# A change to a kernel

A Trainium2 kernel in raw Bass. Each change is traced through the code before it is run; then its result is given, and at the end why.

## The inputs

From the reference program:

~~~python
kernel_name = 'mk_xattn_ffn_d2_seqx_r4_760c85'
~~~

The reference program's inputs, by name, type and shape:

~~~text
x: float32 [16, 256, 256]
ctx_1024: float32 [16, 256, 256]
L0_xattn_Wq: float32 [256, 256]
L0_xattn_Wkv: float32 [32, 256]
L0_xattn_Wc: float32 [256, 256]
L0_ffn_Wr: float32 [8, 256]
L0_ffn_W1: float32 [8, 256, 1024]
L0_ffn_b1: float32 [8, 1024]
L0_ffn_W2: float32 [8, 1024, 256]
L0_ffn_b2: float32 [8, 256]
L1_xattn_ln_gamma: float32 [256]
L1_xattn_ln_beta: float32 [256]
L1_xattn_w_q: float32 [256, 1024]
L1_xattn_w_kv: float32 [256, 2048]
L1_xattn_w_out: float32 [1024, 256]
L1_xattn_b_out: float32 [256]
L1_xattn_gate: float32 [1]
L1_ffn_Wc: float32 [256, 32, 4]
L1_ffn_bc: float32 [32, 4]
L1_ffn_W1: float32 [32, 4, 256, 32]
L1_ffn_b1: float32 [32, 4, 32]
L1_ffn_W2: float32 [32, 4, 256, 32]
L1_ffn_b2: float32 [32, 4, 256]
~~~

## The kernel

This version passes the check below. Parts that the changes do not touch are left out, as marked.

~~~python
from collections import deque
import numpy as np
import concourse.bass as bass
from concourse import mybir
NCONST = 976
TF = 256
NTF = 39
NR = 6
FFN_AT = 60 * 1024
KV_AT = 95 * 1024
WKV_AT = 123 * 1024
W2ROW = 2048 + 256 + 8
U = 128
# ... lines 14 to 17 left out
    def wait_ge(self, sem, n):
        if n > self.passed.get(id(sem), 0):
            self.passed[id(sem)] = n
            self.e.wait_ge(sem, n)
class Chain:
    def __init__(self, sem, w):
        self.sem, self.w, self.n = sem, w, 0
# ... lines 25 to 31 left out
        self.nc, self.at = nc, at
# ... lines 33 to 37 left out
def schedule(ins, outs, late):
    seq = [s for _, s in ins(0)]
    pend = deque()
    def pieces(n, at):
        while n > 0 and pend and at >= pend[0][0]:
            seq.append(pend.popleft()[1])
            n -= 1
    for i in range(U + 4):
        if i < U:
            if i % 8 == 0:
                pieces(len(pend), i)
                if i // 8 + 1 < 16:
                    pend.extend(ins(i // 8 + 1))
            seq.append(("s", i))
        if 1 <= i <= U:
            seq.append(("g", i - 1))
        n = -(-len(pend) // (8 - i % 8))
        pieces(n // 3 + (n % 3 > 0), i)
        if i < U:
            seq.append(("e", i))
        if 3 <= i <= U + 2:
            seq.append(("t", i - 3))
        pieces(n // 3 + (n % 3 > 1), i)
        if i >= 4:
            seq.append(("pv", i - 4))
            if (i - 4) % 8 == 7:
                for s in reversed(outs((i - 4) // 8)):
                    pend.insert(min(len(pend), late), (0, s))
        pieces(n // 3, i)
    pieces(len(pend), i)
    return seq
def build(nc, A, OUT):
# ... lines 70 to 75 left out
    AX = mybir.AxisListType
    def sem(name):
        return nc.alloc_semaphore(name)
    base = nc.sbuf_base if isinstance(nc.sbuf_base, int) else nc.sbuf_base()
    keep = Arena(nc, (base + 31) // 32 * 32)
    PS = [nc.alloc_psum_tensor(f"ps{i}", [128, 512], fp32) for i in range(8)]
    xs = nc.dram_tensor("xs_scratch", (NTF * TF, 256), fp32).ap()
    ys = nc.dram_tensor("ys_scratch", (NTF * TF, 256), fp32).ap()
    qd = [nc.dram_tensor(f"q_scratch{i}", (2, 256, 256), fp32).ap() for i in range(2)]
    ctd = nc.dram_tensor("ctx_scratch", (16, 2, 128, 512), fp32).ap()
    kd = nc.dram_tensor("k_scratch", (16, 128, 2048), fp32).ap()
    vd = nc.dram_tensor("v_scratch", (16, 128, 2048), fp32).ap()
    rpd = nc.dram_tensor("rp_scratch", (128, 128, 256), fp32).ap()
# ... lines 89 to 95 stand in the diff
    MV = keep("MV", [128, 32, 2], fp32)
    MV2 = keep("MV2", [128, 32, 2], fp32)
# ... lines 98 to 101 left out
    SLI = keep("SLI", [128, 2, 32], i32)
    WIX = keep("WIX", [128, NTF + 1], i32)
    base1 = keep.at
    x_v = A["x"].rearrange("(t p) d -> p t d", p=128)
    o_v = OUT.rearrange("(t p) d -> p t d", p=128)
    PAIRS = ((0, 0), (0, 1), (1, 0))
    SB, TB, OB = (0, 1, 2), (3, 4), 5
    def flat(z):
        return z.rearrange("p a b -> p (a b)")
    def mbank(n):
        return PS[(7, 6)[n % 2]]
# ... lines 113 to 149 left out
    class Attn:
# ... lines 151 to 162 left out
        def max_dve(self, e, w, u):
            for x in range(2):
                n = 2 * u + x
                w.wait_ge(self.s_sc, n + 1)
                w.wait_ge(self.s_ex, 2 * (u - 4) + 2)
                e.tensor_reduce(self.NM[:, u % 4, 2 * x:2 * x + 2], PS[SB[n % 3]][:, :].rearrange("p (h j) -> p h j", h=2),
                                AX.X, ALU.max, negate=True).then_inc(self.s_mx, 1)
        def exp_act(self, e, w, u):
            for x in range(2):
                n = 2 * u + x
                w.wait_ge(self.s_mx, n + 1)
                w.wait_ge(self.s_tr, 2 * (u - 4) + 2)
                w.wait_ge(self.s_rc, u - 3)
                for y in range(2):
                    c = 2 * x + y
                    i = e.activation(self.P[u % 4][:, c, :], PS[SB[n % 3]][:, y * 256:y * 256 + 256], ACT.Exp,
                                     bias=self.NM[:, u % 4, c:c + 1], accum_out=self.SM[:, u % 4, c:c + 1])
                i.then_inc(self.s_ex, 1)
        def recip_dve(self, e, w, u):
            w.wait_ge(self.s_ex, 2 * u + 2)
            w.wait_ge(self.s_pn, u - 3)
            e.reciprocal(self.RS[:, u % 4, :], self.SM[:, u % 4, :]).then_inc(self.s_rc, 1)
        def norm_pool(self, e, w, u):
            w.wait_ge(self.s_rc, u + 1)
            w.wait_ge(self.s_ex, 2 * u + 2)
            p = self.P[u % 4][:, :, :]
            e.tensor_tensor(p, p, self.RS[:, u % 4, :].unsqueeze(2).to_broadcast([128, 4, 256]), ALU.mult).then_inc(self.s_pn, 1)
        def turn_pe(self, e, w, u):
            for h in range(2):
                w.wait_ge(self.s_pn, u + 1)
                w.wait_ge(self.s_tv, 2 * u + h - 1)
                for jt in range(2):
                    for lt in range(2):
                        c0 = jt * 256 + lt * 128
                        c = 2 * lt + h if self.heads_last else 2 * h + lt
                        i = e.transpose(PS[TB[h]][:, c0:c0 + 128], self.P[u % 4][:, c, jt * 128:jt * 128 + 128], ident)
                i.then_inc(self.s_tr, 1)
        def turn_act(self, e, w, u, pv_before):
            for h in range(2):
                w.wait_ge(self.s_tr, 2 * u + h + 1)
                w.wait_ge(self.s_pv, pv_before)
                e.activation(self.PT[u % 4][h][:, :], PS[TB[h]][:, :], ACT.Copy).then_inc(self.s_tv, 1)
# ... lines 205 to 230 stand in the diff
    W1K = [mem_w(f"W1K{i}", [128, 2, 2048], f32r) for i in range(2)]
    ctx_v = A["ctxT"].rearrange("(c p) n -> p c n", c=2)
    xs_z = xs.rearrange("(n p) d -> p n d", p=128)
# ... lines 234 to 251 stand in the diff
            stat0["o", s[1]] = len(stat0)
# ... lines 253 to 293 stand in the diff
                w.wait_ge(free, before)
                for cc in range(2):
                    for lt in range(2):
# ... lines 297 to 305 stand in the diff
                        i = e.matmul(M[:, ec * 256:ec * 256 + 256], WQ[:, cc, ec * 128:ec * 128 + 128], XNT[:, cc, :],
                                     start=(cc == 0), stop=(cc == 1))
                i.then_inc(s_qm, 1)
            elif step == "kv":
                w.wait_ge(d_ct[k], 16 * (b // 2 + 1))
                w.wait_ge(free, before)
                for jt in range(2):
                    for cc in range(2):
                        i = e.matmul(M[:, jt * 144:jt * 144 + 144], CT[k][:, cc, jt * 128:jt * 128 + 128], WKV[:, cc, :],
# ... lines 315 to 322 stand in the diff
                        i = e.matmul(M[:, lt * 256:lt * 256 + 256], QT[:, ec, lt * 128:lt * 128 + 128], CT[k][:, ec, :],
                                     start=(ec == 0), stop=(ec == 1))
                i.then_inc(s_am, 1)
            elif step == "oh":
                w.wait_ge(s_oh, b + 1)
                w.wait_ge(free, before)
                for jt in range(2):
                    for mt in range(2):
# ... lines 331 to 339 stand in the diff
                for mt in range(2):
                    for jt in range(2):
# ... lines 342 to 373 stand in the diff
                for lt in range(2):
                    i = normal(e, XN[:, lt, :], X[:, 2 * b + lt, :], 2 * b + lt, MV, RSTD)
                i.then_inc(s_xn, 1)
                if b % 4 == 2 and b < 12:
# ... lines 378 to 400 stand in the diff
                    i = e.max(MX[:, lt, :], M[:, lt * 256:lt * 256 + 256])
# ... lines 402 to 405 left out
                i.then_inc(free, 1)
                w.wait_ge(free, before + 1)
                e.tensor_copy(MIF[:, :], MI[:, :, 0]).then_inc(s_ix, 1)
                w.wait_ge(s_ix, 2 * b + 2)
                w.wait_ge(s_ohm, b)
# ... lines 411 to 433 stand in the diff
                e.tensor_tensor(xv, xv, M[:, :], ALU.add).then_inc(free, 1)
# ... lines 435 to 455 stand in the diff
            elif step == "kv":
                at = split_at[b]
                w.wait_ge(d_ct[k], 16 * (b // 2 + 1))
                w.wait_ge(d_cd[k], 32 * (b // 2))
                e.tensor_copy(CHL[k][0][:, :], flat(CT[k][:, :, :])).then_inc(s_spl, 1)
                w.wait_ge(s_spl, at + 1)
                e.tensor_tensor(CHL[k][1][:, :], flat(CT[k][:, :, :]), CHL[k][0][:, :].bitcast(fp32), ALU.subtract).then_inc(s_spl, 1)
                if 2 <= b < 10:
                    ws, hi, lo = (flat(z[:, :, :])[:, 512 * (b - 2):512 * (b - 1)] for z in (WS, *W1K))
                    w.wait_ge(d_ws_wr_wc1, 16)
                    e.tensor_copy(hi, ws).then_inc(s_spl, 1)
                    w.wait_ge(s_spl, at + 3)
                    e.tensor_tensor(lo, ws, hi.bitcast(fp32), ALU.subtract).then_inc(s_spl, 1)
    def sp_l0(e, w):
        e.dma_start(CST[:, :], A["cst"]).then_inc(d_cst, 16)
        e.dma_start(X[:, 0:8, :], x_v[:, 0:8, :]).then_inc(d_x_wf2[0], 16)
        e.dma_start(WQ[:, :, :], A["wq0"]).then_inc(d_w0_w1, 16)
        e.dma_start(WKV[:, :, :], A["wkv0"]).then_inc(d_w0_w1, 16)
# ... lines 474 to 491 stand in the diff
                    e.dma_start(ctd[b, j], CHL[k][j][:, :].bitcast(fp32)).then_inc(d_cd[k], 16)
                if b == 1:
                    e.dma_start(WS[:, :, :], A["w1kv"]).then_inc(d_ws_wr_wc1, 16)
                if b < 3:
                    e.dma_start(X[:, 8 * b + 8:8 * b + 16, :], x_v[:, 8 * b + 8:8 * b + 16, :]).then_inc(d_x_wf2[b + 1], 16)
                else:
                    m = NTF * TF // 128 // 13
                    w.wait_ge(s_ms, 1)
                    w.wait_ge(d_zero, 16 * (b - 3))
                    e.dma_start(xs_z[:, m * (b - 3):m * (b - 2), :], ZERO[:, :].unsqueeze(1).to_broadcast([128, m, 256])).then_inc(d_zero, 16)
            elif step == "am" and b + 2 < 16:
                w.wait_ge(s_am, b + 1)
                w.wait_ge(s_spl, split_at[b] + 2)
# ... lines 505 to 508 left out
    mem = Arena(nc, base1)
# ... lines 510 to 521 left out
    mem = Arena(nc, base1 + FFN_AT)
# ... lines 523 to 528 left out
    CHR = [mem_k(f"CHR{i}", [128, 2, 512], f32r) for i in range(3)]
# ... lines 530 to 536 stand in the diff
    s_nf, s_rt, s_rx, s_rl = sem("xnf"), sem("xnfT"), sem("xt2"), sem("logits")
    s_chain, s_lg, s_le, s_c, s_cum = sem("route"), sem("logit_max"), sem("logit_exp"), sem("chosen"), sem("counts")
    s_wix, s_sli, s_kvm, s_kve = sem("wix"), sem("sli"), sem("kvmm"), sem("kvs")
    KVB = (2, 3, 4, 5, 7)
# ... lines 541 to 546 left out
    def kv_pe(e, w, b):
        w.wait_ge(d_kc[b % 3], 16 * (b // 3 + 1))
        c = [CHR[b % 3][:, j, :].rearrange("p (a b) -> p a b", a=2) for j in range(2)]
        for n in range(8):
            t = 8 * b + n
            M = PS[KVB[t % 5]]
# ... lines 553 to 560 left out
            else:
                jt, c0 = (n - 4) // 2, 1024 + n % 2 * 512
# ... lines 563 to 567 left out
    def pe_route(e, w):
# ... lines 569 to 590 left out
        e.matmul(PS[1][:, 0:256], ones, flat(v3("C")), start=True, stop=True).then_inc(s_cum, 1)
        for b in range(3, 16):
            kv_pe(e, w, b)
    def act_route(e, w):
        for b in range(16):
            w.wait_ge(s_rt, b + 1)
            w.wait_ge(s_rl, b - 1)
            e.activation(flat(XT2[b % 2][:, :, :]), PS[b % 2][:, :], ACT.Copy).then_inc(s_rx, 1)
        w.wait_ge(s_lg, 1)
# ... lines 600 to 606 stand in the diff
        for b in range(3):
            e.dma_start(CHR[b][:, :, :].bitcast(fp32), ctd[b].rearrange("x p c -> p x c")).then_inc(d_kc[b], 16)
        for b in range(16):
            for n in range(8):
# ... lines 611 to 622 stand in the diff
            for t in (2 * b, 2 * b + 1):
                i = normal(e, XNF[:, t, :], X[:, t, :], t, MV, RSTD)
# ... lines 625 to 627 left out
        e.tensor_copy(flat(v3("L")), PS[6][:, 0:256]).then_inc(s_chain, c.up())
        c.hold()
        e.tensor_reduce(r32["mx"][:, :], v3("L"), AX.X, ALU.max).then_inc(s_chain, c.up())
        c.hold()
        e.tensor_tensor(v3("L"), v3("L"), b8("mx"), ALU.subtract).then_inc(s_lg, 1)
        w.wait_ge(s_le, 1)
        e.tensor_reduce(r32["s"][:, :], v3("E"), AX.X, ALU.add).then_inc(s_chain, c.up())
        c.hold()
        e.reciprocal(r32["s"][:, :], r32["s"][:, :]).then_inc(s_chain, c.up())
        c.hold()
        e.tensor_tensor(v3("P"), v3("E"), b8("s"), ALU.mult).then_inc(s_chain, c.up())
        for k, oh in ((0, "O1"), (1, "O2")):
# ... lines 640 to 656 left out
        e.tensor_copy(flat(v3("T")), PS[1][:, 0:256]).then_inc(s_chain, c.up())
# ... lines 658 to 695 left out
        for k, oh in ((0, "O1"), (1, "O2")):
# ... lines 697 to 703 left out
    def load_we1(e, i):
        e.indirect_dma_start(out=WE1[i % 2][:, :], out_offset=None, in_=A["we1"][:, :],
                             in_offset=bass.IndirectOffsetOnAxis(ap=WIX[:, i:i + 1], axis=0)).then_inc(d_we1[i % 2], 16)
    def load_we2(e, i):
        e.indirect_dma_start(out=WE2[i % 2][:, :], out_offset=None, in_=A["we2"][:, :],
                             in_offset=bass.IndirectOffsetOnAxis(ap=WIX[:, i:i + 1], axis=0)).then_inc(d_we2[i % 2], 16)
# ... lines 710 to 725 left out
    mem = Arena(nc, base1)
# ... lines 727 to 877 left out
    mem = Arena(nc, base1)
# ... lines 879 to 891 left out
    mem.at = attn_at
    V1 = [mem(f"V1{i}", [128, 2, 1024], fp32) for i in range(2)]
    OT1 = [[mem(f"OT1{i}{j}", [128, 8, 256], f32r) for j in range(2)] for i in range(2)]
    TMP1 = mem("TMP1", [128, 256], fp32)
# ... lines 896 to 902 stand in the diff
    s_qm1, s_qh, s_kh, s_kl = sem("qmm1"), sem("q1_hi"), sem("k1_hi"), sem("k1_lo")
# ... lines 904 to 922 left out
    def pe_l1(e, w):
        for s in seq1:
            step, n = s[0], s[1]
            if step in ("p1b", "q", "o"):
                M, free, before = m1(s)
            if step == "s":
                b, p = n // 8, n % 8
                _, ready, at = m1(("q", b, p // 2))
# ... lines 931 to 971 left out
            elif step == "o":
                lt = s[2]
                w.wait_ge(s_wl, 4)
                w.wait_ge(a1.s_ot, 2 * (8 * n + 8))
                w.wait_ge(free, before)
# ... lines 977 to 981 left out
    def dve_l1(e, w):
# ... lines 983 to 989 stand in the diff
            w.wait_ge(s_ca, 4 * b + 4)
            stats_dve(e, w, stat1["a", b], 2 * b, 2, MV, RSTD, lambda t: X[:, t, :])
# ... lines 992 to 1001 left out
        for i in range(2):
            for n in range(2):
                scale = 1.0 if i else 0.125
# ... lines 1005 to 1007 left out
        for s in seq1:
            step, n = s[0], s[1]
            if step in ("p1b", "q", "o"):
                M, free, before = m1(s)
# ... lines 1012 to 1061 left out
    def act_l1(e, w):
# ... lines 1063 to 1069 left out
        for s in seq1:
# ... lines 1071 to 1075 left out
            elif step == "q":
                M, _, _ = m1(s)
                w.wait_ge(s_qm1, 4 * n + s[2] + 1)
                w.wait_ge(a1.s_sc, keys_read(n, s[2]))
                e.activation(flat(Q1[0][:, 2 * s[2]:2 * s[2] + 2, :]), M[:, :], ACT.Copy).then_inc(s_qh, 1)
            elif step == "kk":
                w.wait_ge(d_kl, 16 * (n + 1))
                w.wait_ge(a1.s_sc, keys_read(n, s[2]))
                e.activation(flat(K1[0][:, 2 * s[2]:2 * s[2] + 2, :]), KS[:, 512 * s[2]:512 * s[2] + 512], ACT.Copy).then_inc(s_kh, 1)
    def pool_l1(e, w):
        def c_gather(b):
            w.wait_ge(s_ca, 4 * b)
# ... lines 1088 to 1094 stand in the diff
        newton_pool(e, w, stat1["m", 0], 0, 2, RSTD2)
        for s in seq1:
# ... lines 1097 to 1131 left out
    mem = Arena(nc, base1)
    PMT = mem("PMT", [128, 4096], fp32)
# ... lines 1134 to 1203 left out
    def dve_perm(e, w):
# ... lines 1205 to 1215 left out
        for n in range(19):
# ... lines 1217 to 1234 left out
            if 0 <= b < 16:
                lv = LT3[:, :].rearrange("p (n t) -> p n t", t=32)
                pv = PMT[:, b * 256:b * 256 + 256].rearrange("p (n t) -> p n t", t=32)
# ... lines 1238 to 1264 left out
    def pool_perm(e, w):
        for b in range(16):
# ... lines 1267 to 1271 left out
            e.tensor_tensor(lo, x, hi.bitcast(fp32), ALU.subtract).then_inc(s_x3p, 1)
    def sp_perm(e, w):
        e.dma_start(WC1[:, :, :], A["wc1"]).then_inc(d_ws_wr_wc1, 16)
        e.dma_start(BC1[:, :], A["bc1"]).then_inc(d_ws_wr_wc1, 16)
        e.dma_start(B1[:, :], A["b1_1"]).then_inc(d_wf1, 16)
        e.dma_start(B2[:, :], A["b2_1"]).then_inc(d_wf1, 16)
        e.dma_start(WF1[:, :, :, :], A["wf1"]).then_inc(d_wf1, 16)
    mem = mem_b
    WF2 = mem("WF2", [128, 32, 256], fp32)
    IM = [mem(f"IM{i}", [128, 4, 128], fp32) for i in range(2)]
# ... lines 1282 to 1290 stand in the diff
            k = q % 2
            w.wait_ge(s_im, q + 1)
            w.wait_ge(d_x_wf2[q // 8], 32)
            for p in range(2):
                w.wait_ge((s_e0, s_e1)[p], q - 1)
                for j in range(2):
                    m = e.matmul(PS[2 * k + p][:, j * 256:j * 256 + 256], IM[k][:, 2 * p + j, :], WF2[:, q, :], start=True, stop=True)
                m.then_inc(s_fm, 1)
# ... lines 1299 to 1313 left out
    def dve_down(e, w):
        def inner(q):
            if q < 32:
                w.wait_ge(s_fm, 2 * (q - 1))
                e.tensor_tensor(IM[q % 2][:, :, :], INT[:, q, :].unsqueeze(1).to_broadcast([128, 4, 128]),
                                gmask.unsqueeze(2).to_broadcast([128, 4, 128]), ALU.mult).then_inc(s_im, 1)
        inner(0)
# ... lines 1321 to 1354 stand in the diff
            w = Waits(e)
# ... lines 1356 to 1367 left out
        def _(e):
# ... lines 1369 to 1381 left out
        def _(e):
# ... lines 1383 to 1395 left out
        def _(e):
# ... lines 1397 to 1408 left out
        def _(e):
# ... lines 1410 to 1421 left out
def constants():
    c = np.zeros((128, NCONST), np.float32)
    p = np.arange(128)
    c[:, 0:128] = np.eye(128)
# ... lines 1426 to 1432 stand in the diff
    c[:, 712] = p
    c[:, 713:717] = p[:, None] // 32 == np.arange(4)
    c[:, 720:976] = np.tile(np.linspace(0.0, 1e-6, 32, dtype=np.float32), 8)
    return c
def layout(i):
    def half(w):
# ... lines 1439 to 1447 stand in the diff
    we2[:, :, 2304:2312] = f["L0_ffn_b1"].reshape(8, 8, 128).transpose(0, 2, 1)
    return {
        "x": f["x"].reshape(4096, 256),
        "ctxT": np.ascontiguousarray(f["ctx_1024"].reshape(4096, 256).T),
# ... lines 1452 to 1458 stand in the diff
        "w1q": half(f["L1_xattn_w_q"]),
        "w1kv": half(f["L1_xattn_w_kv"]),
        "w1o": np.ascontiguousarray(f["L1_xattn_w_out"].reshape(8, 128, 256).transpose(1, 0, 2)),
# ... lines 1462 to 1483 left out
~~~

## The check

Each version is built for the chip and then run in the instruction-level simulator with its race detector on. The run must end, and the outputs must be finite and agree with the reference within bounds. A version can fail by a data race, a semaphore race, a deadlock, NaN or inf, wrong values, a read of memory that it has not written, or a refusal by the build. The simulator fills memory that was never written with NaN and refuses most reads of bytes that still belong to an earlier tile.

## Change 1, to the kernel above

~~~diff
--- before.py
+++ after.py
@@ -89,7 +89,8 @@
     X = keep("X", [128, 32, 256], fp32)
     CST = keep("CST", [128, NCONST], fp32)
     ident, ustrict, ones = CST[:, 0:128], CST[:, 128:256], CST[:, 256:384]
-    iota256, mask2, erev = CST[:, 384:640], CST[:, 640:642], CST[:, 648:656]
+    iota256, erev = CST[:, 384:640], CST[:, 648:656]
+    keymul, keyadd = CST[:, 640:641], CST[:, 641:642]
     k256, tidx, pidx, tie = CST[:, 656:672], CST[:, 672:672 + NTF], CST[:, 712:713], CST[:, 720:976]
     gmask = CST[:, 713:717]
     ST = keep("ST", [128, 32, 6], fp32)
@@ -205,26 +206,31 @@
     mem = Arena(nc, base1)
     WQ = mem("WQ", [128, 2, 256], fp32)
     WKV = mem("WKV", [128, 2, 144], fp32)
-    WC = mem("WC", [128, 4, 256], fp32)
+    WC = mem("WC", [128, 2, 256], fp32)
     CT = [mem(f"CT{i}", [128, 2, 256], fp32) for i in range(2)]
     XN = mem("XNa", [128, 2, 256], fp32)
     XNT = mem("XNTa", [128, 2, 256], fp32)
     QT = mem("QT", [128, 2, 256], fp32)
     QH = mem("QH", [128, 2, 256], f32r)
     QL = mem("QL", [128, 2, 256], f32r)
-    QS = [mem(f"QS{i}", [128, 8, 256], f32r) for i in range(2)]
+    QS = [mem(f"QS{i}", [128, 8, 256], f32r) for i in range(3)]
     CKV = mem("CKV", [128, 2, 144], fp32)
     MX = mem("MX", [128, 2, 8], fp32)
     MI = mem("MI", [128, 2, 8], u32)
     MIF = mem("MIF", [128, 2], fp32)
     OH = mem("OH", [128, 2, 256], fp32)
     OHT = mem("OHT", [128, 2, 256], fp32)
-    MKB = [mem(f"MKB{i}", [128, 2, 256], f32r) for i in range(2)]
-    MVV = [mem(f"MVV{i}", [128, 2, 32], fp32) for i in range(2)]
+    MKS = [mem(f"MKS{i}", [128, 256], f32r) for i in range(3)]
+    MVV = [mem(f"MVV{i}", [128, 2, 32], fp32) for i in range(3)]
+    NM0 = [mem(f"NM0{i}", [128, 2, 16], fp32) for i in range(2)]
+    NMT = mem("NMT", [16, 256], f32r)
+    PT0 = [[mem(f"PT0{i}{j}", [128, 512], fp32) for j in range(2)] for i in range(4)]
     OT = [mem(f"OT{i}", [128, 4, 256], fp32) for i in range(2)]
+    RS0 = mem("RS0", [128, 2, 16], fp32)
+    ON = mem("ON", [128, 2, 256], fp32)
+    ONT = mem("ONT", [128, 2, 256], fp32)
     ZERO = mem("ZERO", [128, 256], fp32)
     CHL = [[mem(f"CHL{i}{j}", [128, 512], f32r) for j in range(2)] for i in range(2)]
-    a0 = Attn(0, mem, True)
     mem_w = Arena(nc, base1 + WKV_AT - 16 * 1024)
     assert mem.at <= mem_w.at
     WS = mem_w("WS", [128, 2, 2048], fp32)
@@ -234,18 +240,42 @@
     d_cst, d_w0_w1, d_ws_wr_wc1, d_zero = sem("d_cst"), sem("d_w0_w1"), sem("d_ws_wr_wc1"), sem("d_zero")
     d_x_wf2 = [sem(f"d_x_wf2{i}") for i in range(4)]
     d_ct = [sem(f"d_ct{i}") for i in range(2)]
-    d_qw = sem("d_qw")
-    d_qs = [sem(f"d_qs{i}") for i in range(2)]
+    d_qw, d_nm = sem("d_qw"), sem("d_nm")
+    d_qs = [sem(f"d_qs{i}") for i in range(3)]
     d_cd = [sem(f"d_cd{i}") for i in range(2)]
-    s_xn, s_xt, s_qm, s_q = sem("xn0"), sem("xnt0"), sem("qmm0"), sem("qhl0")
+    s_xn, s_xt, s_qm, s_qh0, s_ql0 = sem("xn0"), sem("xnt0"), sem("qmm0"), sem("q_hi"), sem("q_lo")
     s_cm, s_am, s_ix, s_oh, s_ohm, s_gm = (sem(n) for n in ("ckvmm", "argmm", "argix", "onehot", "onehotT", "memmm"))
-    s_mh, s_wo, s_spl, s_ms = sem("mkhi"), sem("outmm0"), sem("ctxsplit"), sem("memsets")
-    seq0 = schedule(lambda b: [(0, (p, b)) for p in ("x", "xt", "q", "kv", "am", "oh", "mk")], lambda b: [("o", b)], 1)
-    use0, stat0, nsplit = {}, {("ln", 0): 0}, 0
-    split_at = {}
+    s_mh, s_mv, s_wo, s_spl, s_ms = sem("keys0"), sem("mvv0"), sem("outmm0"), sem("ctxsplit"), sem("memsets")
+    s_sc0, s_mx0, s_nt, s_nx = sem("score0"), sem("rowmax0"), sem("maxT"), sem("maxT_out")
+    s_st0, s_ex0, s_pv0, s_ot0 = sem("scoreT0"), sem("exp0"), sem("pv0"), sem("ot0")
+    s_otm, s_rs0, s_onm = sem("otT"), sem("recip0"), sem("onT")
+    s_m0 = [sem(f"mbank0{i}") for i in range(2)]
+    LAG = 11
+    def steps_l0():
+        pre = ("xt", "q", "kv", "am", "oh", "mk")
+        seq = [("x", 0)] + [(p, 0) for p in pre] + [("x", 1)]
+        for i in range(U + LAG + 6):
+            b, j = i // 8, i % 8
+            if i < U:
+                seq.append(("s", i))
+            if 0 <= i - LAG < U:
+                seq.append(("st", i - LAG))
+            v = i - LAG - 1
+            if 0 <= v < U and v % 2:
+                seq.append(("pv", v))
+            todo = {0: [("nm", b - 1), ("xt", b + 1)], 1: [("q", b + 1)], 2: [("kv", b + 1), ("am", b + 1)], 4: [("ot", b - 2), ("oh", b + 1)],
+                    5: [("on", b - 2), ("mk", b + 1)], 6: [("o", b - 2)], 7: [("x", b + 2)]}
+            seq.extend(s for s in todo.get(j, []) if 0 <= s[1] < 16)
+        return seq
+    seq0 = steps_l0()
+    use0, stat0, split_at = {}, {("ln", 0): 0}, {}
+    nsplit = 0
     for s in seq0:
-        if s[0] in ("xt", "q", "kv", "am", "oh", "mk", "o"):
+        if s[0] in ("nm", "xt", "q", "kv", "am", "oh", "mk", "on", "o"):
             use0[s] = len(use0)
+        if s[0] == "ot":
+            for lt in range(2):
+                use0["ot", s[1], lt] = len(use0)
         if s[0] == "x" and s[1] % 4 == 2 and s[1] < 12:
             stat0["ln", s[1] // 4 + 1] = len(stat0)
         if s[0] == "o":
@@ -253,41 +283,57 @@
         if s[0] == "kv":
             split_at[s[1]] = nsplit
             nsplit += 2 if not 2 <= s[1] < 10 else 4
-    NSPLIT = nsplit
     def m0(s):
         n = use0[s]
-        return mbank(n), a0.s_m[n % 2], n // 2
+        return mbank(n), s_m0[n % 2], n // 2
+    def heads_of(z):
+        return z.rearrange("p (h d) -> p h d", d=32)
     def pe_l0(e, w):
+        def copied(s):
+            _, ready, at = m0(s)
+            w.wait_ge(ready, at + 1)
         for s in seq0:
             step, n = s
             b, k = n, n % 2
-            if step in ("xt", "q", "kv", "am", "oh", "mk", "o"):
+            if s in use0:
                 M, free, before = m0(s)
             if step == "s":
-                u = n
-                b, p = u // 8, u % 8
-                k = b % 2
-                w.wait_ge(d_qs[k], 64 * (b // 2 + 1))
-                _, ready, at = m0(("mk", b))
-                w.wait_ge(ready, at + 1)
-                for x in range(2):
-                    i = 2 * u + x
-                    w.wait_ge(a0.s_ex, i - 2)
-                    e.matmul(PS[SB[i % 3]][:, :], QS[k][:, p, x * 128:x * 128 + 128], flat(MKB[k][:, :, :]),
-                             start=True, stop=True).then_inc(a0.s_sc, 1)
-            elif step == "t":
-                a0.turn_pe(e, w, n)
-            elif step == "pv" and n % 2:
-                u = n
-                b = u // 8
-                w.wait_ge(a0.s_tv, 2 * u + 2)
-                w.wait_ge(a0.s_ot, u // 2)
+                b, p = n // 8, n % 8
+                w.wait_ge(d_qs[b % 3], 96 * (b // 3 + 1))
+                w.wait_ge(s_mh, 3 * b + 3)
+                w.wait_ge(s_mx0, 2 * n - 1)
+                for lt in range(2):
+                    for h in range(2):
+                        i = e.matmul(PS[SB[(2 * n + h) % 3]][:, lt * 256:lt * 256 + 256],
+                                     QS[b % 3][64 * h:64 * h + 48, p, lt * 128:lt * 128 + 128], MKS[b % 3][64 * h:64 * h + 48, :],
+                                     start=True, stop=True)
+                        if lt == 1:
+                            i.then_inc(s_sc0, 1)
+            elif step == "st":
+                b, p = n // 8, n % 8
+                w.wait_ge(d_nm, 32 * b + 32)
+                w.wait_ge(s_ex0, 2 * n)
+                for jt in range(2):
+                    for h in range(2):
+                        i = e.matmul(PS[TB[h]][:, jt * 256:jt * 256 + 256], MKS[b % 3][64 * h:64 * h + 49, jt * 128:jt * 128 + 128],
+                                     QS[b % 3][64 * h:64 * h + 49, p, :], start=True, stop=True)
+                i.then_inc(s_st0, 1)
+            elif step == "pv":
+                b, g = n // 8, n // 2
+                w.wait_ge(s_ex0, 2 * n + 2)
+                w.wait_ge(s_mv, b + 1)
+                w.wait_ge(s_ot0, g - 1)
                 for jt in range(2):
                     for h in range(4):
-                        i = e.matmul(PS[OB][32 * h:32 * h + 32, 0:256], MVV[b % 2][:, jt, :],
-                                     a0.PT[(u - 1 + h // 2) % 4][h % 2][:, jt * 256:jt * 256 + 256],
-                                     start=(jt == 0), stop=(jt == 1))
-                i.then_inc(a0.s_pv, 1)
+                        i = e.matmul(PS[OB][32 * h:32 * h + 32, g % 2 * 256:g % 2 * 256 + 256], MVV[b % 3][:, jt, :],
+                                     PT0[(n - 1 + h // 2) % 4][h % 2][:, jt * 256:jt * 256 + 256], start=(jt == 0), stop=(jt == 1))
+                i.then_inc(s_pv0, 1)
+            elif step == "nm":
+                w.wait_ge(s_mx0, 16 * b + 16)
+                w.wait_ge(free, before)
+                for lt in range(2):
+                    i = e.transpose(M[0:16, lt * 128:lt * 128 + 128], NM0[k][:, lt, :], ident)
+                i.then_inc(s_nt, 1)
             elif step == "xt":
                 w.wait_ge(d_cst, 16)
                 w.wait_ge(s_xn, b + 1)
@@ -297,9 +343,8 @@
                         i = e.transpose(M[:, cc * 256 + lt * 128:cc * 256 + lt * 128 + 128], XN[:, lt, cc * 128:cc * 128 + 128], ident)
                 i.then_inc(s_xt, 1)
             elif step == "q":
-                _, ready, at = m0(("xt", b))
                 w.wait_ge(d_w0_w1, 48)
-                w.wait_ge(ready, at + 1)
+                copied(("xt", b))
                 w.wait_ge(free, before)
                 for ec in range(2):
                     for cc in range(2):
@@ -315,8 +360,7 @@
                                      start=(cc == 0), stop=(cc == 1))
                 i.then_inc(s_cm, 1)
             elif step == "am":
-                _, ready, at = m0(("q", b))
-                w.wait_ge(ready, at + 1)
+                copied(("q", b))
                 w.wait_ge(free, before)
                 for lt in range(2):
                     for ec in range(2):
@@ -331,9 +375,8 @@
                         i = e.transpose(M[:, jt * 256 + mt * 128:jt * 256 + mt * 128 + 128], OH[:, mt, jt * 128:jt * 128 + 128], ident)
                 i.then_inc(s_ohm, 1)
             elif step == "mk":
-                for of in ("oh", "kv"):
-                    _, ready, at = m0((of, b))
-                    w.wait_ge(ready, at + 1)
+                copied(("oh", b))
+                copied(("kv", b))
                 w.wait_ge(free, before)
                 for jt in range(2):
                     e.matmul(M[:, 0:256], CKV[:, jt, 0:128], OHT[:, jt, :], start=(jt == 0), stop=(jt == 1))
@@ -342,32 +385,46 @@
                         i = e.matmul(M[:, 256 + mt * 16:272 + mt * 16], OHT[:, jt, mt * 128:mt * 128 + 128],
                                      CKV[:, jt, 128:144], start=(jt == 0), stop=(jt == 1))
                 i.then_inc(s_gm, 1)
+            elif step == "ot":
+                w.wait_ge(s_ot0, 4 * b + 4)
+                for lt in range(2):
+                    M, free, before = m0(("ot", b, lt))
+                    w.wait_ge(free, before)
+                    for g in range(4):
+                        i = e.transpose(M[:, g * 128:g * 128 + 128], OT[k][:, g, lt * 128:lt * 128 + 128], ident)
+                    i.then_inc(s_otm, 1)
+            elif step == "on":
+                copied(("ot", b, 0))
+                copied(("ot", b, 1))
+                w.wait_ge(free, before)
+                for ec in range(2):
+                    for lt in range(2):
+                        i = e.transpose(M[:, ec * 256 + lt * 128:ec * 256 + lt * 128 + 128], ON[:, lt, ec * 128:ec * 128 + 128], ident)
+                i.then_inc(s_onm, 1)
             elif step == "o":
-                w.wait_ge(a0.s_ot, 4 * b + 4)
+                copied(("on", b))
                 w.wait_ge(free, before)
                 for lt in range(2):
-                    for g in range(4):
-                        i = e.matmul(M[:, lt * 256:lt * 256 + 256], OT[k][:, g, lt * 128:lt * 128 + 128], WC[:, g, :],
-                                     start=(g == 0), stop=(g == 3))
+                    for ec in range(2):
+                        i = e.matmul(M[:, lt * 256:lt * 256 + 256], ONT[:, ec, lt * 128:lt * 128 + 128], WC[:, ec, :],
+                                     start=(ec == 0), stop=(ec == 1))
                 i.then_inc(s_wo, 1)
     def dve_l0(e, w):
         w.wait_ge(d_x_wf2[0], 16)
         stats_dve(e, w, 0, 0, 8, MV, RSTD, lambda t: X[:, t, :])
+        w.wait_ge(d_cst, 16)
         for s in seq0:
             step, n = s
             b, k = n, n % 2
-            if step in ("xt", "q", "kv", "am", "oh", "mk", "o"):
+            if s in use0:
                 M, free, before = m0(s)
             if step == "s":
-                w.wait_ge(d_cst, 16)
-                a0.max_dve(e, w, n)
-            elif step == "g":
-                a0.recip_dve(e, w, n)
-            elif step == "pv" and n % 2:
-                u = n
-                w.wait_ge(a0.s_pv, u // 2 + 1)
-                w.wait_ge(s_wo, u // 8 - 1)
-                e.tensor_copy(OT[u // 8 % 2][:, u % 8 // 2, :], PS[OB][:, 0:256]).then_inc(a0.s_ot, 1)
+                b, p = n // 8, n % 8
+                for h in range(2):
+                    w.wait_ge(s_sc0, 2 * n + h + 1)
+                    w.wait_ge(s_nt, b - 1)
+                    e.tensor_reduce(NM0[b % 2][:, :, 8 * h + p], PS[SB[(2 * n + h) % 3]][:, :].rearrange("p (l j) -> p l j", l=2),
+                                    AX.X, ALU.max, negate=True).then_inc(s_mx0, 1)
             elif step == "x":
                 w.wait_ge(s_nw, newton_done(stat0["ln", b // 4]))
                 w.wait_ge(s_xt, b)
@@ -378,23 +435,10 @@
                     c = b // 4 + 1
                     w.wait_ge(d_x_wf2[c], 16)
                     stats_dve(e, w, stat0["ln", c], 8 * c, 8, MV, RSTD, lambda t: X[:, t, :])
-            elif step == "xt":
-                w.wait_ge(s_xt, b + 1)
-                w.wait_ge(s_qm, b)
-                e.tensor_copy(flat(XNT[:, :, :]), M[:, :]).then_inc(free, 1)
             elif step == "q":
-                w.wait_ge(s_qm, b + 1)
-                w.wait_ge(s_am, b)
-                e.tensor_scalar(flat(QT[:, :, :]), M[:, :], 0.25, None, ALU.mult).then_inc(free, 1)
-                w.wait_ge(free, before + 1)
+                w.wait_ge(s_qh0, b + 1)
                 w.wait_ge(d_qw, 32 * b)
-                e.tensor_copy(flat(QH[:, :, :]), flat(QT[:, :, :])).then_inc(s_q, 1)
-                w.wait_ge(s_q, 2 * b + 1)
-                e.tensor_tensor(flat(QL[:, :, :]), flat(QT[:, :, :]), flat(QH[:, :, :]).bitcast(fp32), ALU.subtract).then_inc(s_q, 1)
-            elif step == "kv":
-                w.wait_ge(s_cm, b + 1)
-                w.wait_ge(s_gm, b)
-                e.tensor_copy(flat(CKV[:, :, :]), M[:, 0:288]).then_inc(free, 1)
+                e.tensor_tensor(flat(QL[:, :, :]), flat(QT[:, :, :]), flat(QH[:, :, :]).bitcast(fp32), ALU.subtract).then_inc(s_ql0, 1)
             elif step == "am":
                 w.wait_ge(s_am, b + 1)
                 for lt in range(2):
@@ -411,23 +455,29 @@
                 for lt in range(2):
                     i = e.tensor_scalar(OH[:, lt, :], iota256, MIF[:, lt:lt + 1], None, ALU.is_equal)
                 i.then_inc(s_oh, 1)
-            elif step == "oh":
-                w.wait_ge(s_ohm, b + 1)
-                w.wait_ge(s_gm, b)
-                e.tensor_copy(flat(OHT[:, :, :]), M[:, :]).then_inc(free, 1)
             elif step == "mk":
                 w.wait_ge(s_gm, b + 1)
-                w.wait_ge(a0.s_sc, 16 * (b - 1))
-                for x in range(2):
-                    i = e.tensor_scalar(MKB[k][:, x, :], M[:, 0:256], mask2[:, x:x + 1], None, ALU.mult)
-                i.then_inc(s_mh, 1)
-                w.wait_ge(s_mh, b + 1)
-                for x in range(2):
-                    e.scalar_tensor_tensor(MKB[k][64:128, x, :], M[64:128, 0:256], mask2[64:128, x:x + 1],
-                                           MKB[k][64:128, x, :].bitcast(fp32), ALU.mult, ALU.subtract)
-                w.wait_ge(s_ms, 3)
-                w.wait_ge(a0.s_pv, 4 * (b - 1))
-                e.tensor_copy(MVV[k][:, :, 0:16], M[:, 256:288].rearrange("p (a b) -> p a b", a=2)).then_inc(free, 1)
+                w.wait_ge(s_st0, 8 * (b - 2))
+                e.tensor_scalar(MKS[b % 3][:, :], M[:, 0:256], keymul, keyadd, ALU.mult, ALU.add).then_inc(s_mh, 1)
+                w.wait_ge(s_mh, 3 * b + 1)
+                for h in range(2):
+                    r = slice(64 * h + 32, 64 * h + 48)
+                    e.tensor_tensor(MKS[b % 3][r, :], M[r, 0:256], MKS[b % 3][r, :].bitcast(fp32), ALU.subtract).then_inc(s_mh, 1)
+                w.wait_ge(s_ms, 5)
+                w.wait_ge(s_pv0, 4 * (b - 2))
+                w.wait_ge(s_mh, 3 * b + 3)
+                e.tensor_copy(MVV[b % 3][:, :, 0:16], M[:, 256:288].rearrange("p (a b) -> p a b", a=2)).then_inc(free, 1)
+                w.wait_ge(free, before + 1)
+            elif step == "ot":
+                w.wait_ge(s_onm, b)
+                for lt in range(2):
+                    M, free, before = m0(("ot", b, lt))
+                    o = heads_of(M[:, :])
+                    w.wait_ge(s_otm, 2 * b + lt + 1)
+                    e.reciprocal(RS0[:, lt, :], o[:, :, 16]).then_inc(s_rs0, 1)
+                    w.wait_ge(s_rs0, 2 * b + lt + 1)
+                    e.tensor_tensor(ON[:, lt, :].rearrange("p (h d) -> p h d", d=16), o[:, :, 0:16],
+                                    RS0[:, lt, :].unsqueeze(2).to_broadcast([128, 16, 16]), ALU.mult).then_inc(free, 1)
             elif step == "o":
                 w.wait_ge(s_wo, b + 1)
                 xv = flat(X[:, 2 * b:2 * b + 2, :])
@@ -435,21 +485,62 @@
                 w.wait_ge(free, before + 1)
                 stats_dve(e, w, stat0["o", b], 2 * b, 2, MV, RSTD, lambda t: X[:, t, :])
     def act_l0(e, w):
-        for step, n in seq0:
-            if step == "e":
-                a0.exp_act(e, w, n)
-            elif step == "t":
-                a0.turn_act(e, w, n, (n - 4) // 2 + 1)
+        for s in seq0:
+            step, n = s
+            b, k = n, n % 2
+            if s in use0:
+                M, free, before = m0(s)
+            if step == "st":
+                w.wait_ge(s_st0, n + 1)
+                w.wait_ge(s_pv0, (n - 4) // 2 + 1)
+                for h in range(2):
+                    e.activation(PT0[n % 4][h][:, :], PS[TB[h]][:, :], ACT.Exp).then_inc(s_ex0, 1)
+            elif step == "pv":
+                g = n // 2
+                w.wait_ge(s_pv0, g + 1)
+                w.wait_ge(s_otm, 2 * (n // 8 - 1))
+                e.activation(OT[n // 8 % 2][:, g % 4, :], PS[OB][:, g % 2 * 256:g % 2 * 256 + 256], ACT.Copy).then_inc(s_ot0, 1)
+            elif step == "nm":
+                w.wait_ge(s_nt, b + 1)
+                w.wait_ge(d_nm, 32 * b)
+                e.activation(NMT[:, :], M[0:16, 0:256], ACT.Copy).then_inc(free, 1)
+            elif step == "xt":
+                w.wait_ge(s_xt, b + 1)
+                w.wait_ge(s_qm, b)
+                e.activation(flat(XNT[:, :, :]), M[:, :], ACT.Copy).then_inc(free, 1)
+            elif step == "q":
+                w.wait_ge(s_qm, b + 1)
+                w.wait_ge(s_am, b)
+                w.wait_ge(s_ql0, b)
+                e.activation(flat(QT[:, :, :]), M[:, :], ACT.Copy, scale=0.25).then_inc(free, 1)
+                w.wait_ge(free, before + 1)
+                w.wait_ge(d_qw, 32 * b)
+                e.activation(flat(QH[:, :, :]), flat(QT[:, :, :]), ACT.Copy).then_inc(s_qh0, 1)
+            elif step == "kv":
+                w.wait_ge(s_cm, b + 1)
+                w.wait_ge(s_gm, b)
+                e.activation(flat(CKV[:, :, :]), M[:, 0:288], ACT.Copy).then_inc(free, 1)
+            elif step == "oh":
+                w.wait_ge(s_ohm, b + 1)
+                w.wait_ge(s_gm, b)
+                e.activation(flat(OHT[:, :, :]), M[:, :], ACT.Copy).then_inc(free, 1)
+            elif step == "on":
+                w.wait_ge(s_onm, b + 1)
+                w.wait_ge(s_wo, b)
+                e.activation(flat(ONT[:, :, :]), M[:, :], ACT.Copy).then_inc(free, 1)
     def pool_l0(e, w):
         e.memset(ZERO[:, :], 0.0).then_inc(s_ms, 1)
-        for i in range(2):
-            e.memset(MVV[i][:, :, :], 0.0).then_inc(s_ms, 1)
+        for i in range(3):
+            m = e.memset(MVV[i][:, :, :], 0.0)
+        m.then_inc(s_ms, 1)
+        w.wait_ge(d_cst, 16)
+        for i in range(3):
+            w.wait_ge(s_ms, 2 + i)
+            e.tensor_copy(MVV[i][:, :, 16], ones[:, 0:2]).then_inc(s_ms, 1)
         newton_pool(e, w, 0, 0, 8, RSTD)
         for step, n in seq0:
             b, k = n, n % 2
-            if step == "g":
-                a0.norm_pool(e, w, n)
-            elif step == "x" and b % 4 == 2 and b < 12:
+            if step == "x" and b % 4 == 2 and b < 12:
                 newton_pool(e, w, stat0["ln", b // 4 + 1], 8 * (b // 4 + 1), 8, RSTD)
             elif step == "o":
                 newton_pool(e, w, stat0["o", b], 2 * b, 2, RSTD)
@@ -474,18 +565,26 @@
         e.dma_start(WC[:, :, :], A["wc0"]).then_inc(d_w0_w1, 16)
         for b in range(2):
             e.dma_start(CT[b][:, :, :], ctx_v[:, :, b * 256:b * 256 + 256]).then_inc(d_ct[b], 16)
-        for step, n in seq0:
+        for s in seq0:
+            step, n = s
             b, k = n, n % 2
             if step == "q":
-                w.wait_ge(s_q, 2 * b + 2)
+                w.wait_ge(s_qh0, b + 1)
+                w.wait_ge(s_ql0, b + 1)
                 o = qd[k].rearrange("h (a p) l -> h p a l", a=2)
                 for i, z in enumerate((QH, QL)):
                     e.dma_start(o[i], z[:, :, :].bitcast(fp32)).then_inc(d_qw, 16)
                 w.wait_ge(d_qw, 32 * (b + 1))
-                w.wait_ge(a0.s_sc, 16 * (b - 1))
-                for i in range(4):
-                    e.dma_start(QS[k][32 * i:32 * i + 32, :, :].bitcast(fp32),
-                                qd[k][i % 2].rearrange("(a r) l -> r a l", r=32)).then_inc(d_qs[k], 16)
+                w.wait_ge(s_st0, 8 * (b - 2))
+                for h in range(2):
+                    for i in range(3):
+                        e.dma_start(QS[b % 3][64 * h + 16 * i:64 * h + 16 * i + 16, :, :].bitcast(fp32),
+                                    qd[k][i % 2].rearrange("(n h d) l -> h d n l", h=2, d=16)[h]).then_inc(d_qs[b % 3], 16)
+            elif step == "nm":
+                _, ready, at = m0(s)
+                w.wait_ge(ready, at + 1)
+                for h in range(2):
+                    e.dma_start(QS[b % 3][64 * h + 48:64 * h + 49, :, :].bitcast(fp32), NMT[8 * h:8 * h + 8, :].bitcast(fp32)).then_inc(d_nm, 16)
             elif step == "kv":
                 w.wait_ge(s_spl, split_at[b] + 2)
                 for j in range(2):
@@ -530,7 +629,7 @@
     KVS = [mem_k(f"KVS{i}", [128, 512], fp32) for i in range(8)]
     assert mem_k.at <= base1 + WKV_AT
     d_kc = [sem(f"d_kc{i}") for i in range(3)]
-    d_ks = [sem(f"d_ks{i}") for i in range(4)]
+    d_ks_rp = [sem(f"d_ks_rp{i}") for i in range(4)]
     d_sc = [sem(f"d_sc{i}") for i in range(2)]
     d_we1 = [sem(f"d_we1{i}") for i in range(2)]
     d_we2 = [sem(f"d_we2{i}") for i in range(2)]
@@ -600,7 +699,7 @@
         e.activation(flat(v3("E")), flat(v3("L")), ACT.Exp).then_inc(s_le, 1)
         for t in range(128):
             w.wait_ge(s_kvm, t + 1)
-            w.wait_ge(d_ks[t // 2 % 4], 32 * (t // 8))
+            w.wait_ge(d_ks_rp[t // 2 % 4], 32 * (t // 8))
             e.activation(KVS[t % 8][:, :], PS[KVB[t % 5]][:, :], ACT.Copy).then_inc(s_kve, 1)
     def sp_route(e, w):
         e.dma_start(WR[:, :, :], A["wr0"]).then_inc(d_ws_wr_wc1, 16)
@@ -611,12 +710,12 @@
                 t = 8 * b + n
                 o = (kd if n < 4 else vd)[b][:, n % 4 * 512:n % 4 * 512 + 512]
                 w.wait_ge(s_kve, t + 1)
-                e.dma_start(o, KVS[t % 8][:, :]).then_inc(d_ks[t // 2 % 4], 16)
+                e.dma_start(o, KVS[t % 8][:, :]).then_inc(d_ks_rp[t // 2 % 4], 16)
             if b + 3 < 16:
                 w.wait_ge(s_kvm, 8 * b + 8)
                 e.dma_start(CHR[b % 3][:, :, :].bitcast(fp32), ctd[b + 3].rearrange("x p c -> p x c")).then_inc(d_kc[b % 3], 16)
         for j in range(4):
-            w.wait_ge(d_ks[j], 32 * 16)
+            w.wait_ge(d_ks_rp[j], 32 * 16)
     def dve_route(e, w):
         for b in range(16):
             w.wait_ge(s_nw, newton_done(stat0["o", b]))
@@ -896,7 +995,7 @@
     a1 = Attn(1, mem, False)
     d_kl = sem("d_kl")
     d_wt = [sem(f"d_wt{i}") for i in range(2)]
-    d_gy = [sem(f"d_gy{i}") for i in range(4)]
+    d_gy_out = [sem(f"d_gy_out{i}") for i in range(4)]
     d_vl = [sem(f"d_vl{i}") for i in range(2)]
     s_ca, s_mid, s_wh, s_wl, s_tanh = sem("moe_add"), sem("xn_mid"), sem("wqo_hi"), sem("wqo_lo"), sem("tanh")
     s_xn1, s_xt1, s_xh, s_xs = sem("xn1"), sem("xnT1"), sem("xnp_hi"), sem("xnp_lo")
@@ -983,7 +1082,7 @@
         def c_add(b):
             for j, n in enumerate((0, 2, 1, 3)):
                 t, k = 2 * b + n // 2, n % 2
-                w.wait_ge(d_gy[n], 16 * (b + 1))
+                w.wait_ge(d_gy_out[n], 16 * (b + 1))
                 if k:
                     w.wait_ge(s_ca, 4 * b + j - 1)
                 e.scalar_tensor_tensor(X[:, t, :], GY[n][:, :], W12[:, k, t:t + 1], X[:, t, :], ALU.mult, ALU.add).then_inc(s_ca, 1)
@@ -1088,7 +1187,7 @@
             for n in range(4):
                 e.indirect_dma_start(
                     out=GY[n][:, :], out_offset=None, in_=ys[:, :],
-                    in_offset=bass.IndirectOffsetOnAxis(ap=SLI[:, n % 2, 2 * b + n // 2:2 * b + n // 2 + 1], axis=0)).then_inc(d_gy[n], 16)
+                    in_offset=bass.IndirectOffsetOnAxis(ap=SLI[:, n % 2, 2 * b + n // 2:2 * b + n // 2 + 1], axis=0)).then_inc(d_gy_out[n], 16)
         c_gather(0)
         newton_pool(e, w, stat1["a", 0], 0, 2, RSTD)
         c_gather(1)
@@ -1282,9 +1381,8 @@
     RP = [mem(f"RP{i}", [128, 1024], fp32) for i in range(4)]
     R2 = [mem(f"R2{i}", [128, 8, 256], fp32) for i in range(NR)]
     XO = [mem(f"XO{i}", [128, 2, 256], fp32) for i in range(4)]
-    d_rp = [sem(f"d_rp{i}") for i in range(4)]
     d_r2 = [sem(f"d_r2{i}") for i in range(NR)]
-    d_out = [sem(f"d_out{i}") for i in range(4)]
+    ks_sent, gy_sent = 32 * 16, 16 * 16
     s_im, s_fm, s_e0, s_e1, s_cm2, s_xo = (sem(n) for n in ("innermask", "downmm3", "rp0", "rp1", "returnmm", "xout"))
     def pe_down(e, w):
         for q in range(32):
@@ -1321,34 +1419,34 @@
         for q in range(32):
             inner(q + 1)
             w.wait_ge(s_fm, 2 * q + 1)
-            w.wait_ge(d_rp[q % 4], 16 * (q // 4))
+            w.wait_ge(d_ks_rp[q % 4], ks_sent + 16 * (q // 4) if q >= 4 else 0)
             e.tensor_copy(RP[q % 4][:, 0:512], PS[2 * (q % 2)][:, :]).then_inc(s_e0, 1)
         for b in range(16):
             w.wait_ge(s_cm2, b + 1)
-            w.wait_ge(d_out[b % 4], 16 * (b // 4))
+            w.wait_ge(d_gy_out[b % 4], gy_sent + 16 * (b // 4) if b >= 4 else 0)
             e.tensor_tensor(flat(XO[b % 4][:, :, :]), flat(X[:, 2 * b:2 * b + 2, :]), PS[b % 8][:, :], ALU.add).then_inc(s_xo, 1)
     def act_down(e, w):
         for q in range(32):
             w.wait_ge(s_fm, 2 * q + 2)
-            w.wait_ge(d_rp[q % 4], 16 * (q // 4))
+            w.wait_ge(d_ks_rp[q % 4], ks_sent + 16 * (q // 4) if q >= 4 else 0)
             e.activation(RP[q % 4][:, 512:1024], PS[2 * (q % 2) + 1][:, :], ACT.Copy).then_inc(s_e1, 1)
         for b in range(16):
             w.wait_ge(s_xo, b + 1)
-            e.dma_start(o_v[:, 2 * b:2 * b + 2, :], XO[b % 4][:, :, :]).then_inc(d_out[b % 4], 16)
+            e.dma_start(o_v[:, 2 * b:2 * b + 2, :], XO[b % 4][:, :, :]).then_inc(d_gy_out[b % 4], 16)
     def sp_down(e, w):
         for j in range(4):
             e.dma_start(WF2[:, 8 * j:8 * j + 8, :], A["wf2"][:, 8 * j:8 * j + 8, :]).then_inc(d_x_wf2[j], 16)
         for q in range(32):
             w.wait_ge(s_e0, q + 1)
             w.wait_ge(s_e1, q + 1)
-            e.dma_start(rpd[:, 4 * q:4 * q + 4, :], RP[q % 4][:, :].rearrange("p (s d) -> p s d", s=4)).then_inc(d_rp[q % 4], 16)
+            e.dma_start(rpd[:, 4 * q:4 * q + 4, :], RP[q % 4][:, :].rearrange("p (s d) -> p s d", s=4)).then_inc(d_ks_rp[q % 4], 16)
         for j in range(4):
-            w.wait_ge(d_rp[j], 16 * 8)
+            w.wait_ge(d_ks_rp[j], ks_sent + 16 * 8)
         for b in range(16):
             w.wait_ge(s_cm2, b - NR + 1)
             e.dma_start(R2[b % NR][:, :, :], rpd[8 * b:8 * b + 8, :, :].rearrange("n s d -> s n d")).then_inc(d_r2[b % NR], 16)
         for j in range(4):
-            w.wait_ge(d_out[j], 16 * 4)
+            w.wait_ge(d_gy_out[j], gy_sent + 16 * 4)
     with nc.Block() as block:
         @block.tensor
         def _(e):
@@ -1426,7 +1524,8 @@
     c[:, 128:256] = p[:, None] < p[None, :]
     c[:, 256:384] = 1.0
     c[:, 384:640] = np.arange(256)
-    c[:, 640:642] = p[:, None] % 32 // 16 == np.arange(2)
+    c[:, 640] = p % 64 != 48
+    c[:, 641] = p % 64 == 48
     c[:, 648:656] = 8 - np.arange(8)
     c[:, 656:672] = TF * np.arange(16)
     c[:, 672:672 + NTF] = np.arange(NTF)
@@ -1439,9 +1538,6 @@
         return np.ascontiguousarray(w.reshape(2, 128, -1).transpose(1, 0, 2))
     f = {k: np.asarray(v) for k, v in i.items()}
     kv = f["L0_xattn_Wkv"].T
-    wc0 = np.zeros((4, 32, 4, 256), np.float32)
-    wc0[:, 0:16] = f["L0_xattn_Wc"].T.reshape(4, 4, 16, 256).transpose(1, 2, 0, 3)
-    wc0 = wc0.reshape(128, 4, 256)
     we2 = np.zeros((8, 128, W2ROW), np.float32)
     we2[:, :, 0:2048] = f["L0_ffn_W2"].reshape(8, 8, 128, 256).transpose(0, 2, 1, 3).reshape(8, 128, 2048)
     we2[:, :, 2048:2304] = f["L0_ffn_b2"][:, None, :]
@@ -1452,7 +1548,7 @@
         "cst": constants(),
         "wq0": half(f["L0_xattn_Wq"].T),
         "wkv0": half(np.concatenate([np.tile(kv[:, 0:16], (1, 8)), kv[:, 16:32]], axis=1)),
-        "wc0": wc0,
+        "wc0": half(f["L0_xattn_Wc"].T),
         "wr0": half(f["L0_ffn_Wr"].T),
         "we1": np.ascontiguousarray(f["L0_ffn_W1"].reshape(8, 2, 128, 1024).transpose(0, 2, 1, 3)).reshape(1024, 2048),
         "we2": we2.reshape(1024, W2ROW),
~~~

### Trace

1. The diff, hunk by hunk.
   - Constants: `mask2` becomes `keymul, keyadd` (CST columns 640, 641).
   - L0 buffers: WC shrinks; QS, MKS and MVV have three slots. NM0, NMT, PT0, RS0, ON and ONT are new. `a0` goes.
   - New semaphores, `steps_l0` and the use0 table over PS[7]/PS[6] with `s_m0`.
   - `pe_l0`: scores, transposed scores "st", "pv", "nm", "ot", "on", "o".
   - `dve_l0`, `act_l0` and `pool_l0`: copies move to ACT; ones go into MVV.
   - `sp_l0`: 48 rows per half of QS, row 48 from NMT.
   - `d_ks`+`d_rp` and `d_gy`+`d_out` are merged, with offsets.
   - `constants` and `wc0` change.

2. Space against `assert mem.at <= mem_w.at`, which is 107*1024 = 109568. WQ through QL sum to 19584. QS 24576 gives 44160, and CKV, MX, MI, MIF, OH and OHT give 49568. MKS 3072, MVV 768, NM0 256 and NMT 1024 give 54688. PT0 16384, OT 8192, RS0 128, ON and ONT 4096, ZERO 1024 and CHL 8192 give 92704. That fits, and it ends below KV_AT = 97280.

3. Arithmetic of the keys. CKV holds K tiled eight times, so row r of M is K dimension r%16. `keymul, keyadd` leave K rounded on rows 0..47 of each half and put 0*K+1 = 1 on row 48. Rows 32..47 become M minus hi. QS takes `qd[k][i % 2]` for i = 0, 1, 2: hi, lo, hi. The products are qh·kh, ql·kh and qh·kl, as needed. Row 48 of QS is the negated maximum, times 1. Its rounding cancels, because the denominator comes from the same exponentials through the ones in MVV column 16.

4. Head order. `"(n h d) l -> h d n l"` puts head 2p+h at slot p. NM0 column `8 * h + p` transposes to NMT row 8h+p, and `NMT[8 * h:8 * h + 8, :]` fills p = 0..7. In "pv", quadrant h with g reads slot n-1+h//2, giving head 4g+h. "ot" puts it at column 32*(4g+h), and ON at 16*(4g+h), which matches `half(Wc.T)`.

5. Score banks. s(n) writes indices 2n and 2n+1 modulo 3, whose last uses were 2n-3 and 2n-2. `w.wait_ge(s_mx0, 2 * n - 1)` covers both: n=2 waits 3 and n=127 waits 253. Do the row tiles at 0 and 64 share a bank at once? h=0 and h=1 go to different banks, and reuse follows the DVE read. "st" likewise uses PS[3] and PS[4], guarded by `s_ex0 >= 2n`.

6. PS[5]. PE writes half g%2 after only `w.wait_ge(s_ot0, g - 1)`, so can copy g-1 still read the bank? The Trainium skill says that two engines on one bank and quadrant collide even at disjoint columns. The other wait is `s_ex0 >= 2n+2`. In seq0, ACT runs st(n-1), copy(n-2), st(n), st(n+1), copy(n). For n=3: copy(1) follows exp 2, exp 3 follows copy(1), and PE waits for 8, which is after exp 3. Per the skill ACT is a strict FIFO, so copy g-1 precedes exp n and no overlap remains. The final ones, n=127 with wait 256, have the same order.

7. PSUM flags in "pv": jt=0 starts each quadrant, and jt=1 adds to the same columns. The start clears the other half's bits, but that group is finished and its data stays.

8. PT0 slot n%4: exp n waits `(n - 4) // 2 + 1`. n=4 waits 1, the pair 0,1 covering slot 0; n=127 waits 62, covering pair 122,123. OT slot: `s_otm >= 2*(b-1)` covers ot(b-2).

9. QS and MKS slots. SP waits `s_st0 >= 8*(b-2)`, so block b-3 is finished. For b+1 this is st(8b-9), which PE issues at i=8b+2, one step after q(b+1) in seq0. Does SP block what PE needs? st(8b-9) needs `d_nm` of block b-2, sent at i=8(b-1), and exp 8b-10, which precedes q(b+1) on ACT. Neither depends on this SP step. MVV: `s_pv0 >= 4*(b-2)`, and mk(b+1) falls at 8b+5 while pv(8b-9) is at 8b+3.

10. q scratch. Could qd[k] be rewritten while QS loads of b-2 read it? `s_qh0` needs `s_qm`, and q(b) on PE follows s(8(b-1)), after the `d_qs` waits for b-1 and b-2. The loads have landed. The d_qs count is six times 16 = 96.

11. NM chain. nm(b) on PE waits 16b+16 maxima and sits at i=8b+8; st(8b) comes at 8b+11. NM0 reuse waits `s_nt >= b-1`. ACT's NMT write waits `d_nm >= 32*b`, so the two DMAs of a block never mix with the next. Row 48 is disjoint from the rows 0..47 that "s" reads. The DMA goes from [8,256] to [1,8,256]: equal counts and order. Whether the builder wants equal rank cannot be settled from the text.

12. mbank uses. Exactly one increment per use: ACT for nm, xt, q, kv, oh, on; DVE for am, mk, both ot halves and o. Each PE use waits `before`, so the increments on one semaphore are serial.

13. Moved copies. QT waits `s_am >= b` and `s_ql0 >= b`; QH waits `free` and `d_qw`; QL waits `s_qh0`, and by then QT is written. CKV and OHT wait `s_gm >= b`, XNT waits `s_qm`, ONT waits `s_wo`. RS0 is read after `s_rs0`, ON after both `copied(("ot", ...))`.

14. First reads. MVV: three memsets, then ones at s_ms 3, 4, 5; DVE waits 5. All 32 columns are written, so OT has no unwritten rows. The Pool copy reads CST after `d_cst`. MKS rows 0..48 come from one tensor_scalar, and `s_mh >= 3b+3` covers all three writes.

15. End of the schedule. i runs to 144. nm(15) is at 128, pv(127) at 139, ot(15) at 140, on(15) at 141 and o(15) at 142. DVE's last step waits `s_wo` 16, so its route writes come after all PE work in L0. Addresses of the route buffers are left out.

16. Merged semaphores. d_ks: 128/4 = 32 DMAs, 512 = `ks_sent`; RP adds 8 each, and the end wait is 640. d_gy: 16 gathers, 256 = `gy_sent`; outputs add 4, end 320. The first writes to RP and XO (q<4, b<4) need no reuse wait. d_gy_out is raised from Pool and later from ACT. The gathers were all waited for in `c_add`, so the increments do not overlap.

17. Weighing. No race, cycle or unwritten read follows from the printed lines. The riskiest new access is PE writing one half of PS[5] beside ACT's copy of the other; `w.wait_ge(s_ex0, 2 * n + 2)` with ACT's order closes it. What remains is a builder refusal over the row-48 DMA's shape or the shared DMA semaphore. The forecast is that it passes.

Verdict before the run: it passes the check (chance of passing: 79 in 100).

### Result

The version deadlocked.

~~~text
DeadlockException: Deadlock detected!
simulate(): machine quiescent with 49 timeline(s) still parked — deadlock:
  core 0 I-15892: parked on SemWait { wait: SyncWait { sync_type: semaphore, id: 130, ant_name: Some("memmm"), wait_mode: sem_ge_imm, wait_value: Some(3), wait_reg: None }, receive_overhead_ns: 7 }
  core 0 I-21806: parked on SemWait { wait: SyncWait { sync_type: semaphore, id: 142, ant_name: Some("pv0"), wait_mode: sem_ge_imm, wait_value: Some(1), wait_reg: None }, receive_overhead_ns: 8 }
[cut]
~~~

## Why change 1 failed

Another version passed the same check. Against the failing version (the hunks that bear on the fault; 11 others are left out):

~~~diff
--- before.py
+++ after.py
@@ -238,14 +238,14 @@
     ctx_v = A["ctxT"].rearrange("(c p) n -> p c n", c=2)
     xs_z = xs.rearrange("(n p) d -> p n d", p=128)
     d_cst, d_w0_w1, d_ws_wr_wc1, d_zero = sem("d_cst"), sem("d_w0_w1"), sem("d_ws_wr_wc1"), sem("d_zero")
-    d_x_wf2 = [sem(f"d_x_wf2{i}") for i in range(4)]
+    d_x_wf2_out = [sem(f"d_x_wf2_out{i}") for i in range(4)]
     d_ct = [sem(f"d_ct{i}") for i in range(2)]
     d_qw, d_nm = sem("d_qw"), sem("d_nm")
     d_qs = [sem(f"d_qs{i}") for i in range(3)]
     d_cd = [sem(f"d_cd{i}") for i in range(2)]
     s_xn, s_xt, s_qm, s_qh0, s_ql0 = sem("xn0"), sem("xnt0"), sem("qmm0"), sem("q_hi"), sem("q_lo")
     s_cm, s_am, s_ix, s_oh, s_ohm, s_gm = (sem(n) for n in ("ckvmm", "argmm", "argix", "onehot", "onehotT", "memmm"))
-    s_mh, s_mv, s_wo, s_spl, s_ms = sem("keys0"), sem("mvv0"), sem("outmm0"), sem("ctxsplit"), sem("memsets")
+    s_mh, s_wo, s_spl, s_ms = sem("keys0"), sem("outmm0"), sem("ctxsplit"), sem("memsets")
     s_sc0, s_mx0, s_nt, s_nx = sem("score0"), sem("rowmax0"), sem("maxT"), sem("maxT_out")
     s_st0, s_ex0, s_pv0, s_ot0 = sem("scoreT0"), sem("exp0"), sem("pv0"), sem("ot0")
     s_otm, s_rs0, s_onm = sem("otT"), sem("recip0"), sem("onT")
@@ -321,7 +321,7 @@
             elif step == "pv":
                 b, g = n // 8, n // 2
                 w.wait_ge(s_ex0, 2 * n + 2)
-                w.wait_ge(s_mv, b + 1)
+                copied(("mk", b))
                 w.wait_ge(s_ot0, g - 1)
                 for jt in range(2):
                     for h in range(4):
@@ -467,7 +467,6 @@
                 w.wait_ge(s_pv0, 4 * (b - 2))
                 w.wait_ge(s_mh, 3 * b + 3)
                 e.tensor_copy(MVV[b % 3][:, :, 0:16], M[:, 256:288].rearrange("p (a b) -> p a b", a=2)).then_inc(free, 1)
-                w.wait_ge(free, before + 1)
             elif step == "ot":
                 w.wait_ge(s_onm, b)
                 for lt in range(2):
~~~

`s_mv` is created as `sem("mvv0")` and waited for in "pv" by `w.wait_ge(s_mv, b + 1)`. The code that fills MVV is all printed: the Pool memsets and copies raise `s_ms`, and the DVE copy in "mk" raises `free`. Nothing raises `s_mv`, so it stays 0.

The first pair is pv(1), at i = 13 with b = 0. PE waits there for 1 and never gets it. In seq0, pv(1) stands before mk(2), also at i = 13, so PE has issued only mk(0) and mk(1) and `s_gm` stays at 2. DVE parks at mk(2) on `w.wait_ge(s_gm, b + 1)`, value 3: the message's "memmm". ACT parks at pv(1) on `w.wait_ge(s_pv0, g + 1)`, value 1: the message's "pv0". The printed part does not show the PE wait, but both values follow from it.

The repair removes `s_mv` and uses `copied(("mk", b))`. That waits for the increment of the MVV copy itself, which comes after `w.wait_ge(s_ms, 5)` and the key writes, so it cures the fault and keeps the order. The `free` wait dropped after the copy ordered nothing that "pv" needs.

The code decides the case: a wait above zero needs an incrementer. A chip would hang too, since the Trainium skill's page on debugging hangs lists unsatisfiable semaphore waits as a cause.

The trace in hindsight. Steps 6 to 8 treated "pv" but took up only its `s_ex0` and `s_ot0` waits, its PSUM flags and its PT0 slots. No step visited `w.wait_ge(s_mv, b + 1)`. Step 14 followed MVV up to "DVE waits 5" and stopped at its writer, so how PE learns that MVV is ready was never asked. Searching the diff for `s_mv` gives one definition, one wait and no `then_inc`. `s_nx`, defined nearby, has no increment either but is never waited for and does no harm.

Step 17's "No race, cycle or unwritten read follows" left this fault out: the wait in step 7's own block can never pass. The builder refusal it feared, over the row-48 DMA or the shared DMA semaphore, did not come: the message is from `simulate()`, so this version was built. The failing change's shared `d_gy_out` was not run, as the stop came in L0. The recounted values of steps 5, 8 and 9 hold.

To carry over. When a change adds semaphores, list for each new name every `wait_ge` and every `then_inc`, and check that each waited value can be reached. Follow each new buffer to its reader's wait as well as to its writer.
